# A change to a kernel

A Trainium2 kernel in raw Bass. Each change is traced through the code before it is run; then its result is given, and at the end why.

## The inputs

From the reference program:

~~~python
kernel_name = 'mk_conv_attn_hybrid_d4_conv_nchw256_r2_ca5b5f'
~~~

The reference program's inputs, by name, type and shape:

~~~text
x: float32 [8, 128, 32, 32]
L0_conv_Wq: float32 [64, 128]
L0_conv_bq: float32 [64]
L0_conv_Wk: float32 [64, 128]
L0_conv_bk: float32 [64]
L0_conv_Wv: float32 [128, 128]
L0_conv_bv: float32 [128]
L0_conv_gamma: float32 [1]
L1_conv_weight: float32 [1, 128, 1, 1]
L1_conv_bias: float32 [1, 128, 1, 1]
L2_attn_kln_weight: float32 [8, 1, 16]
L2_attn_kln_bias: float32 [8, 1, 16]
L2_attn_vln_weight: float32 [8, 1, 16]
L2_attn_vln_bias: float32 [8, 1, 16]
L2_ffn_Wr: float32 [128, 8]
L2_ffn_br: float32 [8]
L2_ffn_ln_g: float32 [8, 128]
L2_ffn_ln_b: float32 [8, 128]
L2_ffn_W1: float32 [8, 128, 512]
L2_ffn_b1: float32 [8, 512]
L2_ffn_W2: float32 [8, 512, 128]
L2_ffn_b2: float32 [8, 128]
L3_attn_w_qkv: float32 [384, 128]
L3_attn_b_qkv: float32 [384]
L3_attn_rel_pos: float32 [4, 63]
L3_attn_w_out: float32 [128, 128]
L3_attn_b_out: float32 [128]
L3_ffn_router_w: float32 [8, 128]
L3_ffn_w1: float32 [8, 341, 128]
L3_ffn_w2: float32 [8, 128, 341]
L3_ffn_w3: float32 [8, 341, 128]
~~~

## The kernel

This version passes the check below. Parts that the changes do not touch are left out, as marked.

~~~python
from contextlib import ExitStack
import concourse.bass as bass
from concourse import mybir
ALU = mybir.AluOpType
ACT = mybir.ActivationFunctionType
AX = mybir.AxisListType
F32 = mybir.dt.float32
F32R = mybir.dt.float32r
BF16 = mybir.dt.bfloat16
I32 = mybir.dt.int32
P = 128
B, C, N = 8, 128, 1024
NT = N // P
# ... lines 14 to 16 left out
HALF = 512
# ... lines 18 to 61 left out
def conv_attention(nc, ins, ident, feats, stats, sorted_rows):
    x = ins["x"].rearrange("b c h w -> b c (h w)")
    lag = 2
    with ExitStack() as ctx:
# ... lines 66 to 85 left out
        x_loaded = [t.sem(f"x_loaded{b}") for b in range(B)]
# ... lines 87 to 105 left out
        def _(sp):
            sp.dma_start(feats[:, 0, :], x[0]).then_inc(x_loaded[0], 16)
# ... lines 108 to 117 left out
            for b in range(1, B):
                sp.dma_start(feats[:, b, :], x[b]).then_inc(x_loaded[b], 16)
        @block.gpsimd
        def _(pool):
            pool.memset(zeros[:, :], 0.0).then_inc(zeroed, 1)
            pool.wait_ge(zeroed, 1)
            pool.wait_ge(x_loaded[B - 1], 16)
# ... lines 125 to 133 left out
        def _(pe):
            pe.wait_ge(weights_loaded, 160 + 16)
            for i in range(3):
                turned = pe.transpose(proj[0][:, P * i:P * i + P], wrow[i][:, :], ident[:, :])
            turned.then_inc(weights_turned, 1)
            pe.wait_ge(weights_ready, 1)
            def project(b, item):
                if item == 0:
                    pe.wait_ge(x_loaded[b], 16)
# ... lines 143 to 280 left out
def whiten(nc, ins, ident, feats, stats, tokens):
    with ExitStack() as ctx:
        t = ClearedTools(nc, ctx)
        centred = [t.sbuf(f"centred{i}", [P, N]) for i in range(2)]
        turned = [t.sbuf(f"turned{i}", [P, NT, C]) for i in range(2)]
# ... lines 286 to 297 left out
        turn = [[t.psum(f"turn{i}{h}", [P, HALF]) for h in range(2)] for i in range(2)]
# ... lines 299 to 335 left out
        def _(pe):
            def turn_batch(b, par, first):
# ... lines 338 to 341 left out
                for h in range(2):
                    for j in range(4):
                        at = P * (4 * h + j)
                        done = pe.transpose(turn[par][h][:, P * j:P * j + P], centred[par][:, at:at + P],
                                            ident[:, :])
                    done.then_inc(turn_ready, 1)
            def covariance(b, par, start, stop):
                pe.wait_ge(turned_low, b + 1)
                pe.wait_ge(turned_high, b + 1)
                for j in range(NT):
                    done = pe.matmul(cov[:, 0:P], turned[par][:, j, :], turned[par][:, j, :],
# ... lines 353 to 358 left out
            with pe.Fori(1, B - 2, 2) as b:
# ... lines 360 to 374 left out
            def mix_batch(b, par, first):
# ... lines 376 to 378 left out
                for h in range(2):
                    for j in range(4):
                        at = P * (4 * h + j)
                        done = pe.matmul(turn[par][h][:, P * j:P * j + P], centred[par][:, at:at + P],
# ... lines 383 to 386 left out
            with pe.Fori(2, B - 1, 2) as b:
# ... lines 388 to 390 left out
        def _(act):
            def take(b, par):
                act.wait_ge(turn_ready, b * 2 + 2)
                act.activation(turned[par][:, 4:8, :], turn[par][1][:, :].rearrange("p (a c) -> p a c", a=4),
# ... lines 395 to 397 left out
            with act.Fori(2, B - 1, 2) as b:
# ... lines 399 to 404 left out
        def _(dve):
# ... lines 406 to 408 left out
            def centre(b, par, signal):
                dve.tensor_scalar(centred[par][:, :], feats[:, bass.ds(b, 1), :].rearrange("p a n -> p (a n)"),
                                  negmean[:, 0:1], None, ALU.add).then_inc(signal, 1)
            def take(b, par, first):
# ... lines 413 to 415 left out
                dve.tensor_copy(turned[par][:, 0:4, :], turn[par][0][:, :].rearrange("p (a c) -> p a c", a=4)
# ... lines 417 to 421 left out
            with dve.Fori(2, B - 1, 2) as b:
# ... lines 423 to 458 left out
            def give_tokens(b, par):
                for h in range(2):
                    dve.wait_ge(mixed, b * 2 + h + 1)
                    dve.tensor_tensor(tokens[:, bass.ds(b * NT + 4 * h, 4), :],
                                      turn[par][h][:, :].rearrange("p (a c) -> p a c", a=4),
# ... lines 464 to 467 left out
            with dve.Fori(0, B - 3, 2) as b:
# ... lines 469 to 477 left out
class TokenNorm:
# ... lines 479 to 498 left out
    def run(self, dve, tokens, start=0, end=B):
        def stats(b):
            for j in range(2 * NT):
                dve.bn_stats(self.bn[:, bass.ds(b * NT + j, 1), :].rearrange("p a c -> p (a c)"),
                             tokens[:, bass.ds(b * NT + j, 1), :].rearrange("p a c -> p (a c)")
# ... lines 504 to 506 left out
        else:
            with dve.Fori(start, end - 1, 2) as b:
# ... lines 509 to 538 left out
    def apply(self, dve, tokens, b, u):
        for j in range(NT):
            at = bass.ds(b * NT + j, 1)
# ... lines 542 to 544 left out
def linear_attention(nc, ins, ident, tokens):
    with ExitStack() as ctx:
# ... lines 547 to 566 left out
        turn = [t.psum(f"lturn{h}", [P, HALF]) for h in range(2)]
# ... lines 568 to 601 left out
        def _(pool):
# ... lines 603 to 612 left out
            def normalise(b, par, first=False):
                if not first:
                    pool.wait_ge(turn_ready, b - 1)
                at = bass.ds(b * NT, NT)
# ... lines 617 to 623 left out
            with pool.Fori(2, B - 1, 2) as b:
# ... lines 625 to 627 left out
        def _(dve):
# ... lines 629 to 634 left out
            for i, (col, row, over) in enumerate(((0, 0, 1.0 / N), (0, 1, 1.0 / N), (1, 0, 1.0 / N), (1, 1, 1.0))):
# ... lines 636 to 642 left out
            def centre_heads(b, par):
                centre.round(b)
                batch = tokens[:, bass.ds(b * NT, NT), :].rearrange("p j (h d) -> p (j h) d", h=HEADS2)
# ... lines 646 to 657 left out
            def keys(b, par):
# ... lines 659 to 661 left out
                spread = norm.rstd[:, bass.ds(b * NT, NT)].unsqueeze(2).to_broadcast([P, NT, HEADS2])
# ... lines 663 to 681 left out
            def add(b, par):
                dve.wait_ge(result_ready, b + 1)
                for h in range(2):
                    rows4 = tokens[:, bass.ds(b * NT + 4 * h, 4), :]
                    done = dve.tensor_tensor(rows4, rows4, result[h][:, :].rearrange("p (a c) -> p a c", a=4), ALU.add)
                done.then_inc(added, 1)
            def step(b, par, after=True, sums=True, sum2=True):
                if after:
                    centre_heads(b + 1, 1 - par)
                keys(b, par)
                if after:
                    variance(b + 1, 1 - par)
                if sum2:
                    add(b - 2, par)
                if sums:
                    combine(b - 1, 1 - par)
            centre_heads(0, 0)
            variance(0, 0)
            step(0, 0, sums=False, sum2=False)
            step(1, 1, sum2=False)
            with dve.Fori(2, B - 3, 2) as b:
                step(b, 0)
                step(b + 1, 1)
            step(B - 2, 0)
            step(B - 1, 1, after=False)
# ... lines 707 to 710 left out
        def _(act):
# ... lines 712 to 716 left out
            def batch(b, par, after=True):
# ... lines 718 to 720 left out
                for h in range(2):
                    done = act.activation(uT[par][:, HALF * h:HALF * h + HALF], turn[h][:, :], ACT.Copy)
# ... lines 723 to 727 left out
            with act.Fori(2, B - 3, 2) as b:
# ... lines 729 to 733 left out
        def _(pe):
            pe.wait_ge(pool_steps, 4)
            def batch(b, par, first=False):
# ... lines 737 to 739 left out
                for j in range(NT):
                    done = pe.transpose(turn[j // 4][:, P * (j % 4):P * (j % 4) + P], u[par][:, j, :], ident[:, :])
# ... lines 742 to 762 left out
            with pe.Fori(2, B - 1, 2) as b:
# ... lines 764 to 768 left out
E = 8
# ... lines 770 to 776 left out
class Plan:
    def __init__(self, tiles, parts):
# ... lines 779 to 782 left out
        self.group_of = [g for g, n in enumerate(self.units) for _ in range(n)]
        assert all(n % SEND == 0 for n in tiles)
        assert [(self.first_tile[a], self.first_tile[b]) for a, b in parts] == [(0, PT), (PT, TT)]
    def of_groups(self, scratch):
        return [scratch[n][self.units[:g].count(n)] for g, n in enumerate(self.units)]
GELU_PLAN = Plan([16, 16, 32], [(0, 2), (2, 3)])
SILU_PLAN = Plan([32, 20, 12], [(0, 1), (1, 3)])
class Expert:
    def __init__(self, kind, width):
        self.gelu = kind == "gelu"
        self.width = width
        self.even = width + width % 2
        self.chunks = [(k, min(P, width - k)) for k in range(0, width, P)]
        self.products = 1 if self.gelu else 2
class PartNorm:
# ... lines 798 to 810 left out
    def take_roots(self, act, part):
        at = slice(PT * part, PT * part + PT)
        for i, root in enumerate(self.root):
            act.wait_ge(self.asked, part * len(self.root) + i + 1)
            act.activation(root[:, at], self.eps_var[:, :], ACT.Sqrt).then_inc(self.rooted, 1)
    def take_stats(self, dve, tokens, part):
        for j, tile in enumerate(range(PT * part, PT * part + PT)):
# ... lines 818 to 848 left out
class Route:
    def __init__(self, t, kind, plan, by_vector, router, rbias, ident, tokens, normed, gates, places, owners, tag):
        self.kind, self.plan, self.router, self.rbias, self.ident = kind, plan, router, rbias, ident
        self.tokens, self.normed, self.gates, self.places, self.owners = tokens, normed, gates, places, owners
# ... lines 853 to 867 left out
        self.before = t.sbuf(f"{tag}before", [P, E * PT])
# ... lines 869 to 892 left out
        self.turn, self.score, self.ahead, self.totals = ([None, None] for _ in range(4))
    def use(self, part, turn, score, ahead, totals):
        self.turn[part], self.score[part], self.ahead[part], self.totals[part] = turn, score, ahead, totals
# ... lines 896 to 908 left out
    def turn_batch(self, pe, b):
# ... lines 910 to 915 left out
        for j in range(NT):
            done = pe.transpose(self.turn[part][b % 2][j // 4][:, P * (j % 4):P * (j % 4) + P],
# ... lines 918 to 943 left out
    def take_turned(self, act, b):
# ... lines 945 to 947 left out
        for h in range(2):
            done = act.activation(self.uT[b % 2][:, HALF * h:HALF * h + HALF], self.turn[b // PB][b % 2][h][:, :],
# ... lines 950 to 969 left out
    def place(self, dve, steps, part):
        kind, norm, masks, best, plan = self.kind, self.norm, self.masks, self.best, self.plan
        logits, work, first, before, count = self.logits, self.work, self.first, self.before, self.count
# ... lines 973 to 1002 left out
        for i, tiles in enumerate(tiles_of):
# ... lines 1004 to 1030 left out
        for i, g in enumerate(groups):
# ... lines 1032 to 1037 left out
        for r in range(2):
            for i, tiles in enumerate(tiles_of):
# ... lines 1040 to 1053 left out
        for i, g in enumerate(groups):
# ... lines 1055 to 1061 left out
            steps.then(dve.tensor_copy(self.owners[:, at], self.owner_f[:, at]))
# ... lines 1063 to 1073 left out
def send_group(pool, plan, g, normed, places, sorted_rows, sent):
    for at in range(plan.first_tile[g], plan.first_tile[g + 1]):
        for r in range(2):
            pool.indirect_dma_start(
                out=sorted_rows[g], out_offset=bass.IndirectOffsetOnAxis(ap=places[:, at, r:r + 1], axis=0),
# ... lines 1079 to 1081 left out
class Units:
    TO_UP, TO_DOWN = 2, 4
    def __init__(self, t, kind, plan, sent, w_up, w_down, up_bias, down_bias, ident, tokens, normed, gates, places, owners,
# ... lines 1085 to 1087 left out
        self.NU = plan.all_units
        self.STEPS = self.NU + self.TO_DOWN
        self.kind, self.w_up, self.w_down, self.up_bias, self.down_bias = kind, w_up, w_down, up_bias, down_bias
        self.ident, self.tokens, self.normed, self.gates, self.places = ident, tokens, normed, gates, places
        self.owners, self.sorted_rows, self.sorted_results = owners, sorted_rows, sorted_results
        self.row_units = [x.rearrange("(u p k) c -> u p (k c)", p=P, k=KT) for x in sorted_rows]
        self.result_units = [x.rearrange("(u p k) c -> u p (k c)", p=P, k=KT) for x in sorted_results]
        chunks = len(kind.chunks)
        self.fetch = [t.sbuf(f"{tag}fetch{i}", [P, SEND, 2, C]) for i in range(2)]
        self.xq = [brief.sbuf(f"{tag}xq{i}", [P, KT, C]) for i in range(4)]
        self.yq = [brief.sbuf(f"{tag}yq{i}", [P, KT, C]) for i in range(4)]
        self.xT = [[brief.sbuf(f"{tag}xT_{part}{i}", [P, UNIT], F32R) for part in ("high", "low")] for i in range(2)]
        self.w_now = [brief.sbuf(f"{tag}w_now{i}", [P, 2 * kind.products, kind.even], F32R) for i in range(2)]
        self.b_now = [brief.sbuf(f"{tag}b_now{i}", [P, chunks]) for i in range(2)] if kind.gelu else None
        self.silu = None if kind.gelu else brief.sbuf(f"{tag}silu", [P, chunks, UNIT])
        self.hT = [brief.sbuf(f"{tag}hT{i}", [P, chunks, UNIT]) for i in range(2)]
        pair = [x[:, :].rearrange("p (m c) -> p m c", m=2) for x in banks]
        if kind.gelu:
            self.up = [[pair[2 * i + k] for k in range(2)] for i in range(2)]
            self.turned, self.down = [banks[4], banks[5]], [banks[6], banks[7]]
        else:
            self.up = [[pair[3 * i + k] for k in range(3)] for i in range(2)]
            self.turned, self.down = [banks[6]] * 2, [banks[7]] * 2
        self.alone = 0 if kind.gelu else 1
        self.fetched = [t.sem(f"{tag}fetched{i}") for i in range(2)]
        self.x_loaded = [t.sem(f"{tag}x_loaded{i}") for i in range(4)]
        self.y_stored = [t.sem(f"{tag}y_stored{i}") for i in range(4)]
        self.stepped = t.sem(f"{tag}stepped")
        self.x_high = t.sem(f"{tag}x_high")
        self.xT_ready = t.sem(f"{tag}xT_ready")
        self.w_ready = t.sem(f"{tag}w_ready")
        self.silu_ready = None if kind.gelu else t.sem(f"{tag}silu_ready")
        self.hT_ready = t.sem(f"{tag}hT_ready")
        self.y_ready = t.sem(f"{tag}y_ready")
        self.added = t.sem(f"{tag}added")
        self.added_both = t.sem(f"{tag}added_both")
        self.tiles_added = 0
    def bring(self, pool, groups):
        places, fetch, fetched = self.places, self.fetch, self.fetched
        plan = self.plan
        def fetch_group(g):
            for i in range(4):
                pool.wait_ge(self.y_stored[i], 16 * len(range(i, plan.first_unit[g + 1], 4)))
            for n in range(plan.first_tile[g] // SEND, plan.first_tile[g + 1] // SEND):
                if n >= 2:
                    pool.wait_ge(self.added_both, (n - 1) * SEND)
                for i in range(SEND):
                    for r in range(2):
                        pool.indirect_dma_start(
                            out=fetch[n % 2][:, i, r, :], out_offset=None, in_=self.sorted_results[g],
                            in_offset=bass.IndirectOffsetOnAxis(ap=places[:, n * SEND + i, r:r + 1], axis=0)
                            ).then_inc(fetched[n % 2], 16)
                    if i % 2 == 1:
                        pool.wait_ge(fetched[n % 2], (n // 2 * SEND + i + 1) * 2 * 16)
        for g in groups:
            fetch_group(g)
    def wait_for_stores(self, engine):
        for i in range(4):
            engine.wait_ge(self.y_stored[i], 16 * len(range(i, self.NU, 4)))
    def sync(self, sp):
        plan, NU = self.plan, self.NU
        def load(u):
            g = plan.group_of[u]
            if u == plan.first_unit[g]:
                sp.wait_ge(self.sent[g], 2 * plan.tiles[g] * 16)
            if u >= 4:
                sp.wait_ge(self.stepped, u - 3)
            sp.dma_start(self.xq[u % 4][:, :, :].rearrange("p k c -> p (k c)"), self.row_units[g][u - plan.first_unit[g]]
                         ).then_inc(self.x_loaded[u % 4], 16)
        def store(u):
            g = plan.group_of[u]
            sp.wait_ge(self.y_ready, u + 1)
            sp.dma_start(self.result_units[g][u - plan.first_unit[g]], self.yq[u % 4][:, :, :].rearrange("p k c -> p (k c)")
                         ).then_inc(self.y_stored[u % 4], 16)
        for u in range(NU):
            load(u)
            if u >= self.TO_DOWN + 4:
                store(u - self.TO_DOWN - 4)
        for u in range(NU - self.TO_DOWN - 4, NU):
            store(u)
        for i in range(4):
            sp.wait_ge(self.y_stored[i], 16 * len(range(i, NU, 4)))
    def tensor(self, pe):
        kind, chunks, up, w_now, xT, hT = self.kind, self.kind.chunks, self.up, self.w_now, self.xT, self.hT
        turned, down, alone = self.turned, self.down, self.alone
        xT_ready, hT_ready, y_ready = self.xT_ready, self.hT_ready, self.y_ready
        def product(out, left, right, part, columns):
# ... lines 1175 to 1185 stand in the diff
                    if kind.gelu:
                        out = up[i][k // 2][:, k % 2, :]
                    elif k < 2:
                        out = up[i][m][:, k, :]
# ... lines 1190 to 1221 stand in the diff
            act.activation(xT[u % 2][0][:, :], self.turned[u % 2][:, 0:UNIT], ACT.Copy).then_inc(self.x_high, 1)
        def act_hidden(u):
            i = u % 2
            act.wait_ge(self.w_ready, u + 1)
            if kind.gelu:
                for k in range(len(chunks)):
                    done = act.activation(hT[i][:, k, :], up[i][k // 2][:, k % 2, :], ACT.Gelu,
                                          bias=self.b_now[i][:, k:k + 1])
                done.then_inc(self.hT_ready, 1)
                return
            if u >= 1:
                act.wait_ge(self.hT_ready, u)
            act.activation(silu[:, 0:2, :], up[i][0][:, :, :], ACT.Silu).then_inc(self.silu_ready, 1)
            width = chunks[2][1]
            act.activation(silu[0:width, 2, :], up[i][2][0:width, 0, :], ACT.Silu).then_inc(self.silu_ready, 1)
        for s in range(self.STEPS - 1):
            act.wait_ge(self.stepped, s + 1)
            if s < self.NU:
                take_x_high(s)
            if 0 <= s - self.TO_UP < self.NU:
                act_hidden(s - self.TO_UP)
    def vector(self, dve):
        kind, chunks, up, w_now, xT, hT, silu = (self.kind, self.kind.chunks, self.up, self.w_now, self.xT, self.hT,
                                                 self.silu)
        def take_weights(u):
            i = u % 2
            if kind.gelu and u >= 2:
                dve.wait_ge(self.hT_ready, u - 1)
            e = dve.value_load(self.owners[0:1, u:u + 1], min_val=0, max_val=E - 1)
            if kind.gelu:
                dve.tensor_copy(self.b_now[i][:, :], self.up_bias[:, bass.ds(e, 1), :].rearrange("p a k -> p (a k)"))
            dve.tensor_copy(w_now[i][:, :, :].rearrange("p m h -> p (m h)"),
                            self.w_up[:, bass.ds(e, 1), :, :].rearrange("p a m h -> p (a m h)")
                            ).then_inc(self.w_ready, 1)
            return e
        def take_x_low(u):
            i = u % 2
            dve.wait_ge(self.x_high, u + 1)
            dve.tensor_tensor(xT[i][1][:, :], self.turned[i][:, 0:UNIT], xT[i][0][:, :].bitcast(F32), ALU.subtract
                              ).then_inc(self.xT_ready, 1)
        def gate_hidden(u):
            i = u % 2
            dve.wait_ge(self.silu_ready, u * 2 + 1)
            dve.tensor_tensor(hT[i][:, 0:2, :], silu[:, 0:2, :], up[i][1][:, :, :], ALU.mult)
            width = chunks[2][1]
            dve.wait_ge(self.silu_ready, u * 2 + 2)
            dve.tensor_tensor(hT[i][0:width, 2, :], silu[0:width, 2, :], up[i][2][0:width, 1, :], ALU.mult
                              ).then_inc(self.hT_ready, 1)
        def take_down(u, e):
            if u >= 4:
                dve.wait_ge(self.y_stored[u % 4], u // 4 * 16)
            product = self.down[u % 2][:, 0:KT * C].rearrange("p (k c) -> p k c", k=KT)
            if kind.gelu:
                bias = self.down_bias[:, bass.ds(e, 1), :].to_broadcast([P, KT, C])
                dve.tensor_tensor(self.yq[u % 4][:, :, :], product, bias, ALU.add).then_inc(self.y_ready, 1)
            else:
                dve.tensor_copy(self.yq[u % 4][:, :, :], product).then_inc(self.y_ready, 1)
        adds = {}
        for start, g in self.adds:
            for i, n in enumerate(range(self.plan.first_tile[g], self.plan.first_tile[g + 1])):
                at = start + i // SEND * 7 // 2 + i % SEND // 2
                if at < self.STEPS:
                    adds.setdefault(at, []).append(n)
        experts = {}
        for s in range(self.STEPS):
            dve.wait_ge(self.stepped, s + 1)
            if s >= self.TO_DOWN:
                take_down(s - self.TO_DOWN, experts.pop(s - self.TO_DOWN))
            if s < self.NU:
                take_x_low(s)
                experts[s] = take_weights(s)
            if not kind.gelu and 0 <= s - self.TO_UP < self.NU:
                gate_hidden(s - self.TO_UP)
            for n in adds.get(s, ()):
                self.add_result(dve, n)
    def add_result(self, dve, n):
        tokens, gates, fetch = self.tokens, self.gates, self.fetch
        assert n == self.tiles_added
        self.tiles_added += 1
        part, i = n // SEND, n % SEND
# ... lines 1302 to 1316 left out
class GeluSetup:
    def __init__(self, t, ins, ident, w_up, w_down, up_bias, down_bias, router, rbias, width):
        self.ins, self.ident, self.w_up, self.w_down = ins, ident, w_up, w_down
        self.up_bias, self.down_bias, self.router, self.rbias = up_bias, down_bias, router, rbias
        self.chunks = width // P
        self.raw = t.sbuf("g_raw_up", [P, E, width])
        self.scale = t.sbuf("g_scale", [P, E])
        self.shift = t.sbuf("g_shift", [P, E])
        self.bias = t.sbuf("g_bias", [E * self.chunks, P])
# ... lines 1326 to 1329 left out
    def sync(self, sp):
# ... lines 1331 to 1339 left out
        sp.dma_start(self.w_down[:, :, :, :].rearrange("p e k c -> p (e k) c"),
# ... lines 1341 to 1343 left out
    def tensor(self, pe, bank, _):
        rows = E * self.chunks
# ... lines 1346 to 1348 left out
        for e in range(E):
            for k in range(self.chunks):
                j = e * self.chunks + k
# ... lines 1352 to 1355 left out
    def scalar(self, act, bank, _):
# ... lines 1357 to 1361 left out
        act.activation(self.up_bias[:, :, :].rearrange("p e k -> p (e k)"), bank[:, 0:E * self.chunks], ACT.Copy
# ... lines 1363 to 1374 left out
class Weights:
    def __init__(self, t):
        self.room = t.sbuf("weights", [P, E * (4 * 342 + 3 * C)])
    def of_gelu(self, width):
        flat = self.room
        ends = [2 * E * width, 3 * E * width, 3 * E * width + E * C]
        up, down, bias = (flat[:, a:b] for a, b in zip([0] + ends, ends))
        return (up.bitcast(F32R).rearrange("p (e m h) -> p e m h", e=E, m=2),
                down.rearrange("p (e k c) -> p e k c", e=E, c=C), bias.rearrange("p (e c) -> p e c", e=E))
    def of_silu(self, kind):
        size = E * 4 * kind.even
        up, down = self.room[:, 0:size], self.room[:, size:size + E * len(kind.chunks) * C]
        return (up.bitcast(F32R).rearrange("p (e m h) -> p e m h", e=E, m=4),
                down.rearrange("p (e k c) -> p e k c", e=E, c=C))
class WindowTables:
    def __init__(self, t, ins, ident):
        self.ins, self.ident = ins, ident
# ... lines 1392 to 1400 left out
        self.turned = t.sem("w_turned")
# ... lines 1402 to 1405 left out
        self.loads = 7 + 4 + HEADS3
    def sync(self, sp):
# ... lines 1408 to 1416 left out
        for h in range(HEADS3):
            windows = bass.AP(tensor=rel.tensor, offset=h * (2 * WINDOW - 1), ap=[[1, WINDOW], [1, WINDOW]])
            sp.dma_start(self.toeplitz[WINDOW * h:WINDOW * h + WINDOW, :], windows).then_inc(loaded, 16)
    def tensor(self, pe, bank):
        pe.wait_ge(self.loaded, 16 * self.loads)
        for i in range(4):
            done = pe.transpose(bank[:, P * i:P * i + P], self.rows[:, i, :], self.ident[:, :])
        done.then_inc(self.turned, 1)
        pe.wait_ge(self.weights_ready, 1)
    def scalar(self, act, bank):
        act.wait_ge(self.loaded, 16 * self.loads)
        act.activation(self.qbias[:, 0:1], self.qbias[:, 0:1], ACT.Copy, scale=HD ** -0.5)
        act.wait_ge(self.turned, 1)
        act.activation(self.wT[:, :, :].rearrange("p i c -> p (i c)"), bank[:, :], ACT.Copy
                       ).then_inc(self.weights_ready, 1)
    def gpsimd(self, pool):
        last_bias = self.last_bias
        pool.wait_ge(self.loaded, 16 * self.loads)
# ... lines 1435 to 1451 left out
class WindowAttention:
    def __init__(self, t, tag, tables, tokens, first, end, banks, spare):
# ... lines 1454 to 1458 left out
        def take(name, width):
            nonlocal used
            if used + width > room:
                return t.sbuf(tag + name, [P, width])[:, :]
            used += width
            return flat[:, used - width:used]
# ... lines 1465 to 1474 left out
        self.turn, self.proj = banks[0:2], banks[2:5]
# ... lines 1476 to 1494 left out
    def tensor(self, pe, banks_free, setup=None, route=None):
        turn, proj, score, mixed, result = self.turn, self.proj, self.score, self.mixed, self.result
        u, uT, qT, kT, vs, pT, oT, wT = self.u, self.uT, self.qT, self.kT, self.vs, self.pT, self.oT, self.tables.wT
        def turn_batch(b):
# ... lines 1499 to 1507 left out
            for j in range(NT):
                done = pe.transpose(turn[j // 4][:, P * (j % 4):P * (j % 4) + P], u[:, j, :], self.tables.ident[:, :])
            done.then_inc(self.turn_ready, 1)
        def project(b, h):
            pe.wait_ge(self.uT_ready, b + 1)
            for i, taken in enumerate((self.q_taken, self.k_taken, self.v_taken)):
# ... lines 1514 to 1548 left out
        def set_up(b, h, late):
            for item in setup.items_at(b, h, late):
                pe.wait_ge(self.uT_ready, min(b + 1 + h, self.n))
                setup.turn(pe, item)
# ... lines 1553 to 1558 left out
        def step(b, h):
            project(b, h)
            if route and (b, h) == (0, 0):
                place_rows(route)
            if route and (b, h) == (0, 1):
                pe.wait_ge(self.uT_ready, 2)
                route.count_part(pe, 0)
            if h == 0 and b >= 2:
                give(b - 2, 0)
            if h == 1:
                scores(b, 0)
            elif b >= 1:
                scores(b - 1, 1)
            if setup:
                set_up(b, h, 0)
            if h == 0 and b >= 2:
                give(b - 2, 1)
            if b >= 1:
                mix(b - 1, h)
            if setup:
                set_up(b, h, 1)
            if h == 0 and b < self.n - 1:
                turn_batch(b + 1)
# ... lines 1582 to 1584 left out
        for b in range(self.n):
            for h in range(2):
                step(b, h)
# ... lines 1588 to 1594 left out
    def scalar(self, act, setup=None, route=None):
        turn, proj, mixed, uT, qT, kT, oT = self.turn, self.proj, self.mixed, self.uT, self.qT, self.kT, self.oT
        qbias = self.tables.qbias
        def take_turned(b):
            act.wait_ge(self.turn_ready, b + 1)
            for h in range(2):
                act.activation(uT[b % 2][:, HALF * h:HALF * h + HALF], turn[h][:, :], ACT.Copy)
            act.activation(uT[b % 2][:, N:N + SHIFT], turn[0][:, 0:SHIFT], ACT.Copy).then_inc(self.uT_ready, 1)
# ... lines 1603 to 1626 left out
        def step(b, h):
            take_qk(b, h)
            if h == 1:
                exponent(b, 0)
            elif b >= 1:
                exponent(b - 1, 1)
            if setup:
                set_up(b, h, 0)
            if b >= 1:
                take_mixed(b - 1, h)
            if setup:
                set_up(b, h, 1)
            if h == 0 and b < self.n - 1:
                take_turned(b + 1)
            if route and (b, h) == (0, 0):
                route.exponents(act, 0)
# ... lines 1643 to 1651 left out
        for b in range(self.n):
            for h in range(2):
                step(b, h)
# ... lines 1655 to 1659 left out
    def vector(self, dve, units=None, setup=None, route=None):
# ... lines 1661 to 1706 left out
        def step(b, h):
            if b >= 1:
                after_exp(b - 1, h)
            take_v(b, h)
            if h == 0 and b >= 2:
                add(b - 2, 0)
            if h == 1:
                before_exp(b, 0)
            elif b >= 1:
                before_exp(b - 1, 1)
            if setup:
                set_up(b, h, 0)
            if h == 0 and b >= 2:
                add(b - 2, 1)
            if h == 0 and b < self.n - 1:
                normalise(b + 1)
            if setup:
                set_up(b, h, 1)
            if route and (b, h) == (0, 0):
                for i in range(PB):
                    route.take_scores(dve, i)
                route.place(dve, route.steps, 0)
# ... lines 1729 to 1732 left out
        if units:
            for g, n in enumerate(units.plan.tiles):
# ... lines 1735 to 1741 left out
        for b in range(self.n):
            for h in range(2):
                step(b, h)
# ... lines 1745 to 1756 left out
def gelu_and_first_half(nc, ins, ident, tokens, tables, weights, router_next, sorted_rows, sorted_results):
    kind, plan = Expert("gelu", 512), GELU_PLAN
    W = kind.width
    group_rows, group_results = (plan.of_groups(x) for x in (sorted_rows, sorted_results))
    with ExitStack() as ctx:
# ... lines 1762 to 1764 left out
        owners = t.sbuf("g_owners", [1, plan.all_units], I32)
        w_up, w_down, down_bias = weights.of_gelu(W)
# ... lines 1767 to 1769 left out
        with ExitStack() as routing:
# ... lines 1771 to 1773 left out
            setup = GeluSetup(t, ins, ident, w_up, w_down, up_bias, down_bias, router, rbias, W)
            route = Route(t, kind, plan, (4, 0), router, rbias, ident, tokens, normed, gates, places, owners, "gr_")
# ... lines 1776 to 1854 left out
        with ExitStack() as brief:
            units = Units(t, kind, plan, sent, w_up, w_down, up_bias, down_bias, ident, tokens, normed, gates, places,
                          owners, group_rows, group_results, "gx_", banks, ((46, 0), (60, 1)), Tools(nc, brief))
        following = Expert("silu", 341)
        silu_setup = SiluSetup(t, ins, ident, *weights.of_silu(following), router_next, following, window.turn)
# ... lines 1860 to 1873 left out
        def _(pe):
            units.tensor(pe)
            window.tensor(pe, ((units.hT_ready, units.NU), (units.xT_ready, units.NU), (units.y_ready, units.NU)),
# ... lines 1877 to 1886 left out
class SiluSetup:
    ITEMS = 1 + 3 * E
    def __init__(self, t, ins, ident, w_up, w_down, router, kind, banks):
        self.ins, self.ident, self.kind, self.banks = ins, ident, kind, banks
        self.w_up, self.w_down, self.router = w_up, w_down, router
        self.at_last, self.rest = kind.chunks[-1]
        self.K = len(kind.chunks) - 1
# ... lines 1894 to 1896 left out
        self.raw_down = flat[0][:, 0:E * kind.width].rearrange("p (e h) -> p e h", e=E)
# ... lines 1898 to 1900 left out
        self.turned = t.sem("s_turned")
# ... lines 1902 to 1904 left out
    def sync(self, sp):
# ... lines 1906 to 1908 left out
        for m, name in enumerate(("L3_ffn_w1", "L3_ffn_w3")):
# ... lines 1910 to 1914 left out
        sp.wait_ge(self.turned, 1 + E)
# ... lines 1916 to 1927 left out
    def turn(self, pe, item):
        K, ident = self.K, self.ident
        bank = self.banks[item % 2]
        self.bank_free(pe, max(0, item - 1))
        if item == 0:
            pe.wait_ge(self.loaded[3], 16)
            pe.transpose(bank[:, 0:E], self.raw_router[:, :], ident[0:E, 0:E]).then_inc(self.turned, 1)
            return
        m, e = (item - 1) // E, (item - 1) % E
        pe.wait_ge(self.loaded[m], 16 if m == 2 else 16 * (K + 1))
        for k in range(K):
            part = self.raw_down[:, e, P * k:P * k + P] if m == 2 else self.raw[m][:, e, k, :]
            pe.transpose(bank[:, P * k:P * k + P], part, ident[:, :])
        if m == 2:
            done = pe.transpose(bank[0:self.rest, P * K:P * K + P], self.raw_down[:, e, self.at_last:], ident[:, :])
        else:
            width = self.kind.even - self.at_last
            done = pe.transpose(bank[:, self.at_last:self.kind.even], self.raw[m][0:width, e, K, :],
                                ident[0:width, 0:width])
        done.then_inc(self.turned, 1)
    def take_high(self, act, item):
        K, bank = self.K, self.banks[item % 2]
        act.wait_ge(self.turned, item + 1)
# ... lines 1951 to 1954 left out
        if m == 2:
            act.activation(self.w_down[:, e, 0:K, :], bank[:, 0:P * K].rearrange("p (k c) -> p k c", c=C), ACT.Copy)
            act.activation(self.w_down[0:self.rest, e, K, :], bank[0:self.rest, P * K:P * K + P], ACT.Copy
# ... lines 1958 to 1972 left out
class StoreImages:
    HALVES = 2 * B
    def __init__(self, t, ident, tokens, out, banks, spare):
        self.ident, self.tokens, self.banks = ident, tokens, banks
# ... lines 1977 to 1979 left out
        self.turned = t.sem("oturned")
        self.plane_ready = t.sem("plane_ready")
        self.stored = t.sem("stored")
    def tensor(self, pe, banks_free, tokens_ready):
        for sem, count in banks_free:
            pe.wait_ge(sem, count)
        for i in range(self.HALVES):
# ... lines 1987 to 1992 left out
            done.then_inc(self.turned, 1)
    def scalar(self, act):
        for i in range(self.HALVES):
            act.wait_ge(self.turned, i + 1)
# ... lines 1997 to 2003 left out
def silu_and_second_half(nc, ins, ident, tokens, tables, weights, router, sorted_rows, sorted_results, out):
    kind, plan = Expert("silu", 341), SILU_PLAN
    group_rows, group_results = (plan.of_groups(x) for x in (sorted_rows, sorted_results))
    with ExitStack() as ctx:
# ... lines 2008 to 2010 left out
        owners = t.sbuf("s_owners", [1, plan.all_units], I32)
        w_up, w_down = weights.of_silu(kind)
        normed = t.sbuf("s_normed", [P, TT, C])
        sent = [t.sem(f"sx_sent{g}") for g in range(plan.groups)]
        with ExitStack() as routing:
            t = Tools(nc, routing)
            banks = [t.psum(f"sr_bank{i}", [P, HALF]) for i in range(8)]
            route = Route(t, kind, plan, (4, 4), router, None, ident, tokens, normed, gates, places, owners, "sr_")
            window = WindowAttention(t, "w2_", tables, tokens, PB, B, banks, normed[:, PT:TT, :])
            route.use(0, ((window.mixed, window.result), window.turn), [window.score], *window.turn)
# ... lines 2021 to 2060 left out
        units = Units(t, kind, plan, sent, w_up, w_down, None, None, ident, tokens, normed, gates, places, owners,
# ... lines 2062 to 2074 left out
        def _(pe):
            units.tensor(pe)
            store.tensor(pe, ((units.hT_ready, units.NU),), units.added_both)
# ... lines 2078 to 2094 left out
        ident = t.sbuf("ident", [P, P])
# ... lines 2096 to 2135 left out
~~~

## The check

Each version is built for the chip and then run in the instruction-level simulator with its race detector on. The run must end, and the outputs must be finite and agree with the reference within bounds. A version can fail by a data race, a semaphore race, a deadlock, NaN or inf, wrong values, a read of memory that it has not written, or a refusal by the build. The simulator fills memory that was never written with NaN and refuses most reads of bytes that still belong to an earlier tile.

## Change 1, to the kernel above

~~~diff
--- before.py
+++ after.py
@@ -1175,11 +1175,10 @@
             pe.matmul(out, left[:, part, columns], right[0][:, :], start=True, stop=False)
             pe.matmul(out, left[:, part, columns], right[1][:, :], start=False, stop=False)
             pe.matmul(out, left[:, part + 1, columns], right[0][:, :], start=False, stop=True)
-        def go_up(u):
-            i = u % 2
+        def go_up(u, i):
             pe.wait_ge(xT_ready, u + 1)
             pe.wait_ge(self.w_ready, u + 1)
-            if u >= 2:
+            if not (isinstance(u, int) and u < 2):
                 pe.wait_ge(hT_ready, u - 1)
             for k, (at, width) in enumerate(chunks):
                 for m in range(kind.products):
@@ -1190,32 +1189,42 @@
                     else:
                         out = up[i][2][0:width, m, :]
                     product(out, w_now[i], xT[i], 2 * m, slice(at, at + width))
-        def turn(u):
-            pe.wait_ge(self.x_loaded[u % 4], (u // 4 + 1) * 16)
-            if u >= 2 - alone:
+        def turn(u, i, q, loads):
+            pe.wait_ge(self.x_loaded[q], loads * 16)
+            if not (isinstance(u, int) and u < 2 - alone):
                 pe.wait_ge(xT_ready, u - 1 + alone)
             for k in range(KT):
-                done = pe.transpose(turned[u % 2][:, P * k:P * k + P], self.xq[u % 4][:, k, :], self.ident[:, :])
+                done = pe.transpose(turned[i][:, P * k:P * k + P], self.xq[q][:, k, :], self.ident[:, :])
             return done
-        def go_down(u):
-            e = pe.value_load(self.owners[0:1, u:u + 1], min_val=0, max_val=E - 1)
+        def go_down(u, i):
+            e = pe.value_load(self.owners[0:1, bass.ds(u, 1)], min_val=0, max_val=E - 1)
             pe.wait_ge(hT_ready, u + 1)
-            if u >= 2 - alone:
+            if not (isinstance(u, int) and u < 2 - alone):
                 pe.wait_ge(y_ready, u - 1 + alone)
             for k in range(KT):
-                for i, (_, width) in enumerate(chunks):
-                    done = pe.matmul(down[u % 2][:, P * k:P * k + C], hT[u % 2][0:width, i, P * k:P * k + P],
-                                     self.w_down[0:width, bass.ds(e, 1), i, :].rearrange("p a c -> p (a c)"),
-                                     start=(i == 0), stop=(i == len(chunks) - 1))
+                for n, (_, width) in enumerate(chunks):
+                    done = pe.matmul(down[i][:, P * k:P * k + C], hT[i][0:width, n, P * k:P * k + P],
+                                     self.w_down[0:width, bass.ds(e, 1), n, :].rearrange("p a c -> p (a c)"),
+                                     start=(n == 0), stop=(n == len(chunks) - 1))
             return done
-        for s in range(self.STEPS):
+        def step(s):
             if 0 <= s - self.TO_UP < self.NU:
-                go_up(s - self.TO_UP)
+                go_up(s - self.TO_UP, s % 2)
             if s < self.NU:
-                done = turn(s)
+                done = turn(s, s % 2, s % 4, s // 4 + 1)
             if s >= self.TO_DOWN:
-                done = go_down(s - self.TO_DOWN)
+                done = go_down(s - self.TO_DOWN, s % 2)
             done.then_inc(self.stepped, 1)
+        fours = self.NU // 4
+        for s in range(8):
+            step(s)
+        with pe.Fori(2, fours - 1) as four:
+            for j in range(4):
+                go_up(four * 4 + j - self.TO_UP, j % 2)
+                turn(four * 4 + j, j % 2, j, four + 1)
+                go_down(four * 4 + j - self.TO_DOWN, j % 2).then_inc(self.stepped, 1)
+        for s in range(4 * fours, self.STEPS):
+            step(s)
     def scalar(self, act):
         kind, chunks, up, xT, hT, silu = self.kind, self.kind.chunks, self.up, self.xT, self.hT, self.silu
         def take_x_high(u):
~~~

### Trace

1. The hunks in order.
- `go_up(u, i)`: the parity `i = u % 2` becomes a parameter, and the guard `u >= 2` becomes `not (isinstance(u, int) and u < 2)`. It touches `up[i]`, `w_now[i]`, `xT[i]`, and waits on `xT_ready`, `w_ready`, `hT_ready`.
- `turn(u, i, q, loads)`: parity, quarter and load count become parameters. It touches `turned[i]`, `xq[q]`, `x_loaded[q]`.
- `go_down(u, i)`: the owner is read through `bass.ds(u, 1)`, and the inner loop variable is renamed from `i` to `n`. It touches `down[i]`, `hT[i]`, `owners`, `y_ready`.
- The loop body becomes `step(s)`. Steps 0 to 7 are unrolled, a `pe.Fori(2, fours - 1)` runs four steps per trip, and the remaining steps are unrolled after it.

2. Indices in the unrolled prologue.
`go_up(s - self.TO_UP, s % 2)` with `TO_UP` = 2 gives u = 0 at s = 2 with i = 0, and u = 1 at s = 3 with i = 1. An even distance keeps the parity.
`turn(s, s % 2, s % 4, s // 4 + 1)` at s = 5 gives turned[1], xq[1], and a wait for 2 * 16 = 32, which the old `(u // 4 + 1) * 16` also gave.
`go_down(s - self.TO_DOWN, s % 2)` with `TO_DOWN` = 4 gives u = 1 at s = 5 with i = 1. All prologue numbers equal the old ones.

3. Does `done` survive the move into a function?
It is now local to `step`. For s in 0..7 the `s < self.NU` branch assigns it, since the count of units is far above 8 (64 tiles, two rows per token, units of KT tiles). For the tail, s >= 4, so `done = go_down(...)` assigns it. No path reaches `done.then_inc` unassigned. As before, the last instruction of the step carries the increment.

4. First trip of the loop, four = 2, steps 8 to 11.
j = 0: `go_up(6, 0)`, `turn(8, 0, 0, 3)`, `go_down(4, 0)`. The old step 8 had go_up(6) with parity 0, turn(8) on xq[0] with 48 awaited, and go_down(4) with parity 0.
j = 3: `go_up(9, 1)`, `turn(11, 1, 3, 3)`, `go_down(7, 1)`. The old 11 // 4 + 1 is 3 and 11 % 4 is 3.
A middle trip, four = 10, j = 1: go_up(39, 1), turn(41, 1, 1, 11), go_down(37, 1). Again 41 // 4 + 1 = 11. Each trip adds four increments to `stepped`, one per j, on the `done` that go_down returns.

5. Are all three calls due in every looped step?
The largest looped step is 4 * fours - 1, which is at most NU - 1, so turn is due. Its s - 2 lies in 0..NU - 1, and s >= 8 makes go_down due. No guard is needed inside the loop.

6. Which end does Fori have? If the end were left out, steps 4 * (fours - 1) to 4 * fours - 1 would vanish, `stepped` would lose four increments, and the other engines would wait for ever.
The definition is not printed. The printed uses have bounds such as `dve.Fori(2, B - 3, 2)`, followed by `step(B - 2, 0)` and `step(B - 1, 1, after=False)`: b takes 2 and 4 whether 5 is included or not. So they do not prove the convention.
They all name the last index of the covered range, though: B - 3 is followed by B - 2, `Fori(1, B - 2, 2)` pairs off 1..6, and `Fori(start, end - 1, 2)` covers start..end - 1. That is the inclusive way of writing, and `fours - 1` followed by `range(4 * fours, ...)` is written the same way. The default step of 1 is also unprinted, because every printed use passes a step. This stays a small doubt.

7. Tail for two possible residues of NU (the `units` lines are left out).
If NU = 88, then fours = 22, the loop covers 8..87 and the tail 88..91. Steps 88 and 89 do go_up(86) and go_up(87), and all four do go_down(84..87).
If NU = 85, then fours = 21, the loop covers 8..83 and the tail 84..88. Step 84 does turn(84, 0, 0, 22), where the old count was 84 // 4 + 1 = 22. The result holds for any residue.

8. The guards on a loop value.
With an expression as u, `isinstance(u, int)` is false, so the wait is always issued. In the loop go_up has u >= 6, turn u >= 8 and go_down u >= 4, so the old guards were true there as well. For integers, `not (u < 2 - alone)` is `u >= 2 - alone`. If the value were instead an int, the comparison would give the same answer. The waits `xT_ready >= u - 1 + alone`, `hT_ready >= u - 1` and `y_ready >= u - 1 + alone` are unchanged in value. Waits on loop expressions already occur: `act.wait_ge(turn_ready, b * 2 + 2)`.

9. The renamed variable in go_down.
The old code used `hT[u % 2][0:width, i, ...]` with i the chunk. Now `hT[i][0:width, n, ...]` has i the parity and n the chunk, `self.w_down[0:width, bass.ds(e, 1), n, :]` takes n, and `start=(n == 0), stop=(n == len(chunks) - 1)` follows it. A leftover `i` in any of them would have broken the accumulation; none is left. In go_up, `i` is not rebound by `for k` or `for m`.

10. The owner read at a loop offset.
`pe.value_load(self.owners[0:1, bass.ds(u, 1)], ...)` now has a register offset. u runs from 4 to 4 * fours - 5, inside the `plan.all_units` columns. Loop slices with `bass.ds` on expressions stand elsewhere, such as `feats[:, bass.ds(b, 1), :]`, but no printed value_load has one; the Trainium skill does not say whether a register load may take such an address. The load sits where it did, ahead of the hT wait, and the writer of `owners` is `place`, whose ordering is untouched.
The value e is loaded anew in each go_down and used only by the matmuls behind it, so it does not go stale across trips.

11. Accumulation groups and banks.
The order per step is still go_up, turn, go_down, on the same banks. The Trainium skill's PSUM page states that a starting matmul clears the written-bits of its whole bank in the quadrants it writes. Each group here runs to its stop before the next begins on the in-order PE, and neither the group order nor the bank choice has changed. No new collision arises, since every wait before a bank reuse keeps its value.

12. Other engines.
`sync` waits for `stepped >= u - 3`, and `scalar` and `vector` wait for `s + 1`; all receive the same NU + 4 increments in the same order, from PE only. The waits after `units.tensor`, such as `(units.hT_ready, units.NU)`, are untouched.

13. Weighing.
The index arithmetic, wait values and increment counts match at the prologue, first trip, middle trip and both tails. The riskiest new access is the owner read through `bass.ds(u, 1)` inside the loop; `go_down(four * 4 + j - self.TO_DOWN, j % 2)` keeps it in range and names the right unit. What remains is the unprinted Fori end and the register-addressed load. The forecast is that the version passes, with a hang or a build refusal as the lesser chances.

Verdict before the run: it passes the check (chance of passing: 84 in 100).

### Result

The version deadlocked.

~~~text
DeadlockException: Deadlock detected!
simulate(): machine quiescent with 17 timeline(s) still parked — deadlock:
  core 0 I-11188: parked on SemWait { wait: SyncWait { sync_type: semaphore, id: 167, ant_name: Some("gx_stepped"), wait_mode: sem_ge_imm, wait_value: Some(81), wait_reg: None }, receive_overhead_ns: 11 }
  core 0 I-4351: parked on SemWait { wait: SyncWait { sync_type: semaphore, id: 167, ant_name: Some("gx_stepped"), wait_mode: sem_ge_imm, wait_value: Some(81), wait_reg: None }, receive_overhead_ns: 0 }
  core 0 I-4923: parked on SemWait { wait: SyncWait { sync_type: semaphore, id: 163, ant_name: Some("gx_y_stored0"), wait_mode: sem_ge_imm, wait_value: Some(352), wait_reg: None }, receive_overhead_ns: 8 }
  core 0 I-5747: parked on SemWait { wait: SyncWait { sync_type: semaphore, id: 169, ant_name: Some("gx_xT_ready"), wait_mode: sem_ge_imm, wait_value: Some(83), wait_reg: None }, receive_overhead_ns: 12 }
  core 0 I-7964: parked on SemWait { wait: SyncWait { sync_type: semaphore, id: 167, ant_name: Some("gx_stepped"), wait_mode: sem_ge_imm, wait_value: Some(81), wait_reg: None }, receive_overhead_ns: 8 }
[cut]
~~~

## Trying a fix

Step 6 named it: `Fori` omits its end. The unrolled step 84's `go_up(82)` waits for `gx_xT_ready` 83, so fours is 21; trips 2 to 19 stop at step 79. Steps 80 to 83 vanish, and `gx_stepped` stays below 81. The end must be `fours`. The message is cut.

~~~diff
--- before.py
+++ after.py
@@ -1219,5 +1219,5 @@
         for s in range(8):
             step(s)
-        with pe.Fori(2, fours - 1) as four:
+        with pe.Fori(2, fours) as four:
             for j in range(4):
                 go_up(four * 4 + j - self.TO_UP, j % 2)
~~~

With the exclusive end, four runs from 2 to 20, so the loop covers steps 8 to 83 and the tail begins at 84 without a gap. All NU + 4 increments of `stepped` arrive, and the same expression suits any residue in both plans. The build already accepted the loop and its owner load, and the GELU run passed through many trips. The SILU loop has not been reached yet and could hide another fault, a small risk. Chance of passing: 91 in 100.

The patched version passed the check.

The run confirms that `Fori` leaves its end out and that the loop now meets the tail. It also ran the SILU loop, which the deadlock had kept out of reach. The patch cures the fault by issuing the four missing steps in each plan; it adds no wait and gives up no part of the change. No other printed place needs mending. The patched version was not run on a chip.

## Why change 1 failed

`Fori` stops before its second argument. The printed code does not define this; it rests on the message's arithmetic and the repair's pass. Before the change, a plain `range(self.STEPS)` issued every step, so no join existed to get wrong.

A chip would hang too (not run), since the Trainium skill's page "Debugging Trainium Hangs" lists unsatisfiable semaphore waits as a cause.

The trace in hindsight. Step 6 asked the right question, and even named the four lost increments and the endless wait. It then leaned on "That is the inclusive way of writing" and left "a small doubt".

That reading had no support. `Fori(2, B - 3, 2)` followed by `step(B - 2, 0)` runs b = 2 and 4; its end, 5, is the last b plus one, which is just what an exclusive end needs. The two-step uses fit both conventions, as the step itself had said, so nothing printed backed the inclusive end. With step 1 the conventions part, and `fours - 1` is right only if the end is included.

Step 7's "the loop covers 8..83" for fours = 21 is false: it covers 8..79. Its "the loop covers 8..87" for fours = 22 is false in the same way (8..83), and so is "The result holds for any residue". Step 5's largest looped step, 4 * fours - 1, and step 10's upper end for u, 4 * fours - 5, are each four too high, though the conclusions that no guard is needed and that u stays in range still stand. Step 12's "the same NU + 4 increments" and step 13's matching counts fall too; four are missing. Step 1's "the remaining steps are unrolled after it" is false as well: steps 4 * fours - 4 to 4 * fours - 1 stand neither in the loop nor after it.

The doubt in step 10 about the register-addressed `value_load` is no fault in this check: the patched version keeps that line and passes.

To carry over. When an unrolled range becomes a `Fori`, count trips under both end conventions and check that loop and tail meet. Earlier uses with step 2 and an end of last index plus one do not show that the end is included.
